# A change to a kernel

A Trainium2 kernel in Tile for eight cores. Each change is traced through the code before it is run; then its result is given, and at the end why.

## The inputs

From the reference program:

~~~python
kernel_name = 'mk_seq_preln_d1_jaxref_r8_d3fe8d'
~~~

The reference program's inputs, by name, type and shape, before any split over the cores:

~~~text
L0_attn_x: bfloat16 [2, 2048, 128]
L0_attn_Wq: bfloat16 [128, 128]
L0_attn_bq: bfloat16 [128]
L0_attn_Wk: bfloat16 [128, 128]
L0_attn_bk: bfloat16 [128]
L0_attn_Wv: bfloat16 [128, 1024]
L0_attn_bv: bfloat16 [1024]
L0_attn_gamma: bfloat16 [128]
L0_attn_beta: bfloat16 [128]
L0_ffn_Wg: bfloat16 [128, 8]
L0_ffn_bg: bfloat16 [8]
L0_ffn_W0: bfloat16 [8, 128, 512]
L0_ffn_b0: bfloat16 [8, 512]
L0_ffn_W1: bfloat16 [8, 128, 512]
L0_ffn_b1: bfloat16 [8, 512]
L0_ffn_W2: bfloat16 [8, 512, 128]
L0_ffn_b2: bfloat16 [8, 128]
~~~

## The kernel

This version passes the check below. Lines that stand in the diff are not repeated here, as marked.

~~~python
import numpy as np
import concourse.bass as bass
import concourse.tile as tile
from concourse import mybir
from concourse.masks import make_identity
F32 = mybir.dt.float32
BF16 = mybir.dt.bfloat16
F16 = mybir.dt.float16
U32 = mybir.dt.uint32
AF = mybir.ActivationFunctionType
OP = mybir.AluOpType
AX = mybir.AxisListType
EPS = 1e-5
SHIFT = 7.0
def input_shard_spec():
    hp = ("core_b", "hbm")
    return {
        "L0_attn_x": ("core_a", None, None),
        "L0_attn_Wq": (None, hp),
        "L0_attn_bq": (hp,),
        "L0_attn_Wk": (None, hp),
        "L0_attn_bk": (hp,),
        "L0_attn_Wv": (None, hp),
        "L0_attn_bv": (hp,),
    }
def kernel(tc, ins, outs):
    nc = tc.nc
    x = ins["L0_attn_x"]
    out = outs[0]
    pe, dve, act, pool, sp = nc.tensor, nc.vector, nc.scalar, nc.gpsimd, nc.sync
    import contextlib
    with contextlib.ExitStack() as st:
        cst = st.enter_context(tc.sbuf_pool(name="cst", bufs=1))
        wrk = st.enter_context(tc.sbuf_pool(name="wrk", bufs=2))
        ppool = st.enter_context(tc.sbuf_pool(name="pp", bufs=6))
        psS = st.enter_context(tc.psum_pool(name="psS", bufs=2))
# ... lines 37 to 60 stand in the diff
        sp.dma_start(out=bvr[:], in_=ins["L0_attn_bv"][:].rearrange("(o c) -> o c", o=1))
        pid = sp.partition_id()
        xrows = x[0][bass.ds((pid % 4) * 512, 512), :]
        w1s = cst.tile([128, 8, 512], BF16, name="w1s")
        w0s = cst.tile([128, 8, 512], BF16, name="w0s")
        w2s = cst.tile([128, 8, 4, 128], BF16, name="w2s")
        w1b = cst.tile([128, 8, 512], BF16, name="w1b")
        w0b = cst.tile([128, 8, 512], BF16, name="w0b")
        W0, W1, W2 = ins["L0_ffn_W0"], ins["L0_ffn_W1"], ins["L0_ffn_W2"]
# ... lines 70 to 88 stand in the diff
        idf = cst.tile([128, 128], F32, name="idf")
# ... lines 90 to 95 stand in the diff
        mhalf = cst.tile([128, 8], F32, name="mhalf")
        ebase = cst.tile([128, 1], F32, name="ebase")
        vall = cst.tile([128, 16, 2, 17], F16, name="vall")
        iota = cst.tile([128, 8], F32, name="iota")
        kT = cst.tile([128, 2048], BF16, name="kT")
        qT = [cst.tile([128, 2048], BF16, name=f"qT{h}") for h in range(2)]
        xff = [cst.tile([128, 128], F32, name=f"xff{u}") for u in range(4)]
        ET = mybir.EngineType
        st.enter_context(tc.manual_schedule(engines={ET.PE, ET.Activation, ET.DVE, ET.Pool}))
# ... lines 105 to 118 stand in the diff
        assert -4.0 * SHIFT / 32.0 == -0.875
        QPAD = float(np.array([0xBF60BF60], dtype=np.uint32).view(np.float32)[0])
        def pad(t, c0, c1, v):
            pool.memset(t[96:128, c0 * 512 : c1 * 512].bitcast(F32), v)
        pad(kT, 0, 1, KPAD)
        pad(qT[0], 0, 1, QPAD)
        pool.memset(oneb[:], 1.0)
        pool.memset(mhalf[:], -0.5)
# ... lines 127 to 132 stand in the diff
        wvl = cst.tile([128, 32], BF16, name="wvl")
        wr3 = cst.tile([128, 2, 96], BF16, name="wr3")
        bq3 = cst.tile([1, 2, 96], BF16, name="bq3")
        wl = cst.tile([128, 3, 96], BF16, name="wl")
        qb = cst.tile([128, 2], F32, name="qb")
        bvb = cst.tile([128, 32], F32, name="bvb")
        xrb = cst.tile([128, 2, 2, 128], F32, name="xrb")
        xT = cst.tile([128, 2048], BF16, name="xT")
        Rb = cst.tile([96, 2048], F32, name="Rb")
        stt_ = cst.tile([128, 16, 6], F32, name="bnst")
        mv = cst.tile([128, 16, 2], F32, name="mv")
        vv = cst.tile([128, 16], F32, name="vv")
        rr = cst.tile([128, 16], F32, name="rr")
# ... lines 146 to 152 stand in the diff
            act.copy(wh[:].rearrange("p a (r c) -> p a r c", r=3), rep)
        def prep_w2():
# ... lines 155 to 162 stand in the diff
                pe.matmul(t[0:96, h : h + 1], wr3[:, h, :], gbb[:],
                          start=(h == 0), stop=False, skip_group_check=True)
                pe.matmul(t[0:96, h : h + 1], bq3[:, h, :], oneb[:],
                          start=False, stop=(h == 1), skip_group_check=True)
        def prep_qb2():
            dve.tensor_copy(qb[0:96, :], wps["q"][0:96, :])
# ... lines 169 to 188 stand in the diff
                    bvb[:, h * 16 : h * 16 + 16].unsqueeze(1).broadcast_to([128, 16, 16]), OP.add)
        def stats(c):
            ns = range(4 * c, 4 * c + 4)
            cs = slice(4 * c, 4 * c + 4)
            for n in ns:
                dve.bn_stats(stt_[:, n, :], xt[:, n, :])
# ... lines 195 to 209 stand in the diff
        def rbc(c, eng):
            rp = psP.tile([128, 512], F32, name="rp", tag="h")
            for k in range(4):
                n = 4 * c + k
                pe.transpose(rp[0:96, k * 128 : k * 128 + 128], rr[:, n : n + 1].broadcast_to([128, 96]), idf[:])
            eng(Rb[:, c * 512 : c * 512 + 512], rp[0:96, :])
        def proj_mm(j, c, ps):
            sl = slice(c * 512, c * 512 + 512)
            pe.matmul(ps[0:96, :], wh[:, j, :], xT[:, sl], start=True, stop=False)
            pe.matmul(ps[0:96, :], wl[:, j, :], xT[:, sl], start=False, stop=True)
        def proj_tmp(c, ps):
            tmp = wrk.tile([96, 512], F32, name="ptmp", tag="ptmp", bufs=3)
            dve.tensor_tensor(tmp[:], ps[0:96, :], Rb[:, c * 512 : c * 512 + 512], OP.mult)
            return tmp
        def proj_hi(j, c, tmp, eng):
            sl = slice(c * 512, c * 512 + 512)
            if j == 0:
                (act.copy if eng is act else eng.tensor_copy)(kT[0:96, sl], tmp[:])
            elif eng is act:
                act.activation(qT[j - 1][0:96, sl], tmp[:], AF.Identity, bias=qb[0:96, j - 1 : j])
            else:
                eng.tensor_scalar(qT[j - 1][0:96, sl], tmp[:], qb[0:96, j - 1 : j], None, OP.add)
        def proj_lo(j, c, tmp, eng):
            sl = slice(c * 512, c * 512 + 512)
            if j == 0:
                eng.tensor_tensor(kT[64:96, sl], tmp[64:96, :], kT[64:96, sl], OP.subtract)
# ... lines 236 to 241 stand in the diff
            tmp = proj_tmp(c, ps)
            proj_hi(j, c, tmp, hi)
            proj_lo(j, c, tmp, lo)
        def vproj(c, tag):
            ns = range(4 * c, 4 * c + 4)
            cs = slice(4 * c, 4 * c + 4)
            vp = psP.tile([128, 4, 32], F32, name="vp", tag=tag)
            for k, n in enumerate(ns):
# ... lines 250 to 255 stand in the diff
        b2f = cst.tile([8, 128], F32, name="b2f")
        b2g = cst.tile([8, 128], F32, name="b2g")
        def prep_expert(e):
            for ws, wb in ((w1s, w1b), (w0s, w0b)):
                pool.tensor_tensor(ws[0:127, e, :], ws[0:127, e, :], wb[0:127, e, :], OP.subtract)
        def prep_gate():
            pool.tensor_tensor(wgf[:], wg[:], wgb[:], OP.subtract)
            pool.tensor_scalar(b2f[:], b2[:], 2.0, None, OP.mult)
            pool.tensor_copy(b2g[:], b2[:])
        P_ = {}
        S_ = {}
        PV = {}
        ST = {}
        def qk(un, st):
            hl, u = un // 2, un % 2
            s = psS.tile([128, 1024], F32, name="S", tag="S")
            for k, (i, c) in enumerate(st):
                o = u * 1024 + c * 512
                pe.matmul(s[:, k * 512 : k * 512 + 512], kT[:, i * 128 : i * 128 + 128], qT[hl][:, o : o + 512], start=True, stop=True)
            S_[(un, tuple(st))] = s
        def ex(un, st):
            s = S_.pop((un, tuple(st)))
            p = ppool.tile([128, 1024], F16, name="p", tag="p")
            act.activation(p[:], s[:], AF.Exp, scale=0.25)
            P_[(un, tuple(st))] = p
        def pvs(un, st, stop=False):
            hl = un // 2
            first = un not in PV
            if first:
                PV[un] = psP.tile([128, 8, 17], F32, name="pvt", tag="pv")
            pv = PV[un]
            p = P_.pop((un, tuple(st)))
            for k, (i, c) in enumerate(st):
                for m in range(4):
                    pe.matmul(pv[:, c * 4 + m, :], p[:, k * 512 + m * 128 : k * 512 + m * 128 + 128], vall[:, i, hl, :],
                              start=(first and k == 0 and m == 0), stop=stop, skip_group_check=True)
        def pre_a(un):
            hl, u = un // 2, un % 2
            pv = PV.pop(un)
            rec = wrk.tile([128, 8], F32, name="rec")
            dve.reciprocal(rec[:], pv[:, :, 16])
            x1 = wrk.tile([128, 128], F32, name="x1")
            x1v = x1[:].rearrange("p (a b) -> p a b", a=8)
            dve.tensor_tensor(x1v, pv[:, :, 0:16], rec[:].unsqueeze(2).broadcast_to([128, 8, 16]), OP.mult)
            dve.tensor_tensor(x1[:], x1[:], xrb[:, hl, u, :], OP.add)
            bs = wrk.tile([128, 6], F32, name="bs")
# ... lines 302 to 326 stand in the diff
            m8 = wrk.tile([128, 8], F32, name="m8")
            i8 = wrk.tile([128, 8], U32, name="i8")
            dve.max(m8[:], lgs[:])
            df = wrk.tile([128, 1], F32, name="df")
            dve.tensor_tensor(df[:], m8[:, 1:2], m8[:, 0:1], OP.subtract)
            e_ = wrk.tile([128, 1], F32, name="ex")
            pool.tensor_tensor(e_[:], ebase[:], df[:], OP.pow)
            dve.max_index(i8[:], m8[:], lgs[:])
            idx = wrk.tile([128, 2], F32, name="idx")
            dve.tensor_copy(idx[:], i8[:, 0:2])
            d["ex"], d["idx"] = e_, idx
        def gate_b(un):
            d = ST[un]
            e_, idx = d["ex"], d["idx"]
            sm = wrk.tile([128, 1], F32, name="sm")
            dve.tensor_scalar(sm[:], e_[:], 1.0, 2.0 if un < 3 else 1.0, OP.add, OP.mult)
            w1 = wrk.tile([128, 1], F32, name="w1")
            dve.reciprocal(w1[:], sm[:])
            w2 = wrk.tile([128, 1], F32, name="w2")
            dve.tensor_tensor(w2[:], w1[:], e_[:], OP.mult)
            c1 = wrk.tile([128, 8], F32, name="c1")
            cc = wrk.tile([128, 8], F32, name="cc")
            dve.tensor_scalar(c1[:], iota[:], idx[:, 0:1], w1[:], OP.is_equal, OP.mult)
# ... lines 350 to 363 stand in the diff
            if big:
                gh = psS.tile([128, 1024], F32, name="S", tag="S")
                g, h = gh[:, 0:512], gh[:, 512:1024]
            else:
                g = psP.tile([128, 512], F32, name="g", tag="g")[:]
                h = psP.tile([128, 512], F32, name="h", tag="h")[:]
            d[("gh", e)] = (g, h)
            for j in range(4):
                pe.matmul(g[:, j * 128 : j * 128 + 128], w1s[:, e, j * 128 : j * 128 + 128], d["xTb"][:], start=(j == 0), stop=(j == 3), skip_group_check=True)
        def ffn_uph(un, e):
            d = ST[un]
            h = d[("gh", e)][1]
            for j in range(4):
                pe.matmul(h[:, j * 128 : j * 128 + 128], w0s[:, e, j * 128 : j * 128 + 128], d["xTb"][:], start=(j == 0), stop=(j == 3), skip_group_check=True)
        def ffn_nl(un, e):
            d = ST[un]
            g, h = d.pop(("gh", e))
            uu = wrk.tile([128, 512], BF16, name="uu")
            if un == 3:
                sl = wrk.tile([128, 512], BF16, name="sl")
                act.activation(sl[:], g, AF.Silu)
                if e % 2 == 1:
                    hc = wrk.tile([128, 512], BF16, name="hc")
                    act.copy(hc[:], h)
                    dve.tensor_tensor(uu[:], sl[:], hc[:], OP.mult)
                else:
                    dve.tensor_tensor(uu[:], sl[:], h, OP.mult)
            else:
                t = wrk.tile([128, 512], F32, name="t")
                act.activation(t[:], g, AF.Tanh, scale=0.5)
                s = wrk.tile([128, 512], F32, name="s")
# ... lines 395 to 406 stand in the diff
                d["res"] = acc
            dve.scalar_tensor_tensor(acc[:], y[:], d["cc"][:, e : e + 1], d["x1"][:], OP.mult, OP.add)
        outr = out[:, :, :].rearrange("b s d -> (b s) d").rearrange("(r h p u) d -> h u p r d", r=8, h=2, u=2)
        def send(un):
            hl, u = un // 2, un % 2
            res = ST[un]["res"]
            ev = cst.tile([128, 8, 128], BF16, name=f"ev{un}")
            with tc.collective(replica_groups=[list(range(8))], shared_outs=[ev[:]], sems=1) as cc:
                (recv,) = cc.sems
                cc.remote_dma_broadcast_einops(ev[:], res[:], remote_sem=recv, repeat="R p f -> S p R f")
                cc.wait_inc(recv, 16, acquire=[ev[:]])
            sp.dma_start(out=outr[hl, u], in_=ev[:])
# ... lines 419 to 585 stand in the diff
~~~

## The check

Each version is built for the chip and then run in the instruction-level simulator with its race detector on. The run must end, and the outputs must be finite and agree with the reference within bounds. A version can fail by a data race, a semaphore race, a deadlock, NaN or inf, wrong values, a read of memory that it has not written, or a refusal by the build. The simulator fills memory that was never written with NaN and refuses most reads of bytes that still belong to an earlier tile. Tile gives a tile its slot at its first write; tiles of one tag take their slots in the order in which the code first writes them, while other ready work may be reordered; a deadlock over slots is found when the kernel is built.

## Change 1, to the kernel above

~~~diff
--- before.py
+++ after.py
@@ -37,24 +37,21 @@
         psP = st.enter_context(tc.psum_pool(name="psP", bufs=1))
         xt = cst.tile([128, 16, 128], BF16, name="xt")
         xsrc = x[0].rearrange("(p n) d -> p n d", n=16)
-        wr = cst.tile([128, 3, 32], BF16, name="wr")
+        wk = cst.tile([128, 32], BF16, name="wk")
+        wq = cst.tile([128, 32], BF16, name="wq")
         wv = cst.tile([128, 256], BF16, name="wv")
         gba = cst.tile([128, 1], BF16, name="gba")
         gbb = cst.tile([128, 1], BF16, name="gbb")
-        bqp = cst.tile([1, 2, 32], BF16, name="bqp")
+        bqr = cst.tile([1, 32], BF16, name="bqr")
         bvr = cst.tile([1, 256], BF16, name="bvr")
         xr = cst.tile([128, 2, 2, 128], BF16, name="xr")
-        dve.memset(wr[:], 0.0)
-        dve.memset(bqp[:], 0.0)
         sp.dma_start(out=xt[:, 0:4, :], in_=xsrc[:, 0:4, :])
-        sp.dma_start(out=wr[:, 0, :], in_=ins["L0_attn_Wk"][:, :])
-        sp.dma_start(out=wr[:, 1, 0:16], in_=ins["L0_attn_Wq"][:, 0:16])
-        sp.dma_start(out=wr[:, 2, 16:32], in_=ins["L0_attn_Wq"][:, 16:32])
         sp.dma_start(out=gba[:], in_=ins["L0_attn_gamma"][:].rearrange("(p o) -> p o", o=1))
+        sp.dma_start(out=wk[:], in_=ins["L0_attn_Wk"][:, :])
+        sp.dma_start(out=wq[:], in_=ins["L0_attn_Wq"][:, :])
         sp.dma_start(out=xt[:, 4:8, :], in_=xsrc[:, 4:8, :])
         sp.dma_start(out=gbb[:], in_=ins["L0_attn_beta"][:].rearrange("(p o) -> p o", o=1))
-        for h in range(2):
-            sp.dma_start(out=bqp[:, h, h * 16 : h * 16 + 16], in_=ins["L0_attn_bq"][h * 16 : h * 16 + 16].rearrange("(o c) -> o c", o=1))
+        sp.dma_start(out=bqr[:], in_=ins["L0_attn_bq"][:].rearrange("(o c) -> o c", o=1))
         sp.dma_start(out=wv[:], in_=ins["L0_attn_Wv"][:, :])
         sp.dma_start(out=xt[:, 8:12, :], in_=xsrc[:, 8:12, :])
         sp.dma_start(out=xt[:, 12:16, :], in_=xsrc[:, 12:16, :])
@@ -70,19 +67,23 @@
         wg = cst.tile([128, 8], BF16, name="wg")
         wgb = cst.tile([128, 8], BF16, name="wgb")
         b2 = cst.tile([8, 128], BF16, name="b2")
-        sp.dma_start(out=w1s[0:127], in_=W1[:, 0:127, :].rearrange("e d h -> d e h"))
-        sp.dma_start(out=w1b[0:127], in_=W1[:, 127:128, :].rearrange("e o h -> o e h").broadcast_to([127, 8, 512]))
-        sp.dma_start(out=w0s[0:127], in_=W0[:, 0:127, :].rearrange("e d h -> d e h"))
-        sp.dma_start(out=w0b[0:127], in_=W0[:, 127:128, :].rearrange("e o h -> o e h").broadcast_to([127, 8, 512]))
-        sp.dma_start(out=w1s[127:128, :, :], in_=ins["L0_ffn_b1"][:, :].unsqueeze(0))
-        sp.dma_start(out=w0s[127:128, :, :], in_=ins["L0_ffn_b0"][:, :].unsqueeze(0))
-        sp.dma_start(out=xr[:], in_=xrows.rearrange("(h p u) d -> p h u d", h=2, u=2))
-        sp.dma_start(out=wg[0:127], in_=ins["L0_ffn_Wg"][0:127, :])
-        dve.memset(wgb[:], 0.0)
-        sp.dma_start(out=wgb[0:127], in_=ins["L0_ffn_Wg"][127:128, :].broadcast_to([127, 8]))
-        sp.dma_start(out=wg[127:128], in_=ins["L0_ffn_bg"][:].unsqueeze(0))
-        sp.dma_start(out=b2[:], in_=ins["L0_ffn_b2"][:, :])
-        sp.dma_start(out=w2s[:], in_=W2[:, :, :].rearrange("e (j p) d -> p e j d", p=128))
+        for k in range(2):
+            es = slice(4 * k, 4 * k + 4)
+            for ws, wb, W in ((w1s, w1b, W1), (w0s, w0b, W0)):
+                sp.dma_start(out=ws[0:127, es], in_=W[es, 0:127, :].rearrange("e d h -> d e h"))
+                sp.dma_start(out=wb[0:127, es], in_=W[es, 127:128, :].rearrange("e o h -> o e h").broadcast_to([127, 4, 512]))
+            if k == 0:
+                sp.dma_start(out=w1s[127:128, :, :], in_=ins["L0_ffn_b1"][:, :].unsqueeze(0))
+                sp.dma_start(out=w0s[127:128, :, :], in_=ins["L0_ffn_b0"][:, :].unsqueeze(0))
+                sp.dma_start(out=xr[:], in_=xrows.rearrange("(h p u) d -> p h u d", h=2, u=2))
+                sp.dma_start(out=wg[0:127], in_=ins["L0_ffn_Wg"][0:127, :])
+                dve.memset(wgb[:], 0.0)
+                sp.dma_start(out=wgb[0:127], in_=ins["L0_ffn_Wg"][127:128, :].broadcast_to([127, 8]))
+                sp.dma_start(out=wg[127:128], in_=ins["L0_ffn_bg"][:].unsqueeze(0))
+                sp.dma_start(out=b2[:], in_=ins["L0_ffn_b2"][:, :])
+        for k in range(2):
+            es = slice(4 * k, 4 * k + 4)
+            sp.dma_start(out=w2s[:, es], in_=W2[es, :, :].rearrange("e (j p) d -> p e j d", p=128))
         scr = cst.tile([128, 1], F32, name="scr")
         zz = cst.tile([128, 512], BF16, name="zz")
         idb = cst.tile([128, 128], BF16, name="idb")
@@ -90,6 +91,7 @@
         amat = cst.tile([128, 128], F32, name="amat")
         gw = cst.tile([128, 128], F32, name="gw")
         wvf = cst.tile([128, 32], F32, name="wvf")
+        gv = cst.tile([128, 32], F32, name="gv")
         bvs = cst.tile([1, 32], F32, name="bvs")
         ones1 = cst.tile([1, 128], F32, name="ones1")
         oneb = cst.tile([1, 1], BF16, name="oneb")
@@ -105,14 +107,15 @@
         dve.memset(idb[:], 0.0)
         pool.affine_select(out=idb[:], in_=idb[:], compare_op=OP.not_equal, fill=1.0, base=0, pattern=[[-1, 128]], channel_multiplier=1)
         dve.memset(scr[:], 1.0)
-        act.activation(scr[:], scr[:], AF.Sqrt)
+        act.activation(scr[:], scr[:], AF.Exp)
         dve.memset(zz[:], 0.0)
         def warm(n, tag):
             wm = psP.tile([128, 512], F32, name="wm", tag=tag)
             for _ in range(n):
                 pe.matmul(wm[:], zz[:, 0:128], zz[:], start=True, stop=True)
-        warm(3, "y")
+        warm(2, "y")
         warm(2, "h")
+        dve.memset(gw[:, 32:96], 0.0)
         dve.tensor_copy(idf[:], idb[:])
         dve.tensor_scalar(amat[:], idf[:], 1.0 / 128.0, None, OP.subtract)
         KPAD = float(np.array([0x3F803F80], dtype=np.uint32).view(np.float32)[0])
@@ -127,6 +130,12 @@
         pool.memset(vall[:], 1.0)
         pool.memset(ones1[:], 1.0)
         pool.memset(ebase[:], 2.718281828459045)
+        pad(qT[0], 1, 2, QPAD)
+        pad(kT, 1, 4, KPAD)
+        for e in range(8):
+            pool.memset(iota[:, e : e + 1], float(e))
+        for u in range(4):
+            pool.memset(xff[u][:, 127:128], 1.0)
         gbf = cst.tile([128, 2], F32, name="gbf")
         wh = cst.tile([128, 3, 96], BF16, name="wh")
         wvh = cst.tile([128, 32], BF16, name="wvh")
@@ -146,7 +155,8 @@
         wps = {}
         def prep_w1():
             dve.tensor_copy(gbf[:, 0:1], gba[:])
-            dve.tensor_scalar(gw[:, 0:96], wr[:].rearrange("p a c -> p (a c)"), gbf[:, 0:1], None, OP.mult)
+            dve.tensor_scalar(gw[:, 0:32], wk[:], gbf[:, 0:1], None, OP.mult)
+            dve.tensor_scalar(gw[:, 32:128].rearrange("p (h c) -> p h c", c=48)[:, :, 0:16], wq[:].rearrange("p (h c) -> p h c", h=2), gbf[:, 0:1], None, OP.mult)
             wps["k"] = psP.tile([128, 128], F32, name="wps", tag="pv")
             pe.matmul(wps["k"][:, 0:96], amat[:], gw[:, 0:96], start=True, stop=True)
             rep = wps["k"][:, 0:96].rearrange("p (a c) -> p a c", a=3).unsqueeze(2).broadcast_to([128, 3, 3, 32])
@@ -155,8 +165,12 @@
             rep = wps["k"][:, 0:96].rearrange("p (a c) -> p a c", a=3).unsqueeze(2).broadcast_to([128, 3, 3, 32])
             dve.tensor_tensor(wl[:].rearrange("p a (r c) -> p a r c", r=3), rep, wh[:].rearrange("p a (r c) -> p a r c", r=3), OP.subtract)
         def prep_qb():
-            pool.tensor_copy(wr3[:].rearrange("p a (r c) -> p a r c", r=3), wr[:, 1:3, :].unsqueeze(2).broadcast_to([128, 2, 3, 32]))
-            pool.tensor_copy(bq3[:].rearrange("p a (r c) -> p a r c", r=3), bqp[:].unsqueeze(2).broadcast_to([1, 2, 3, 32]))
+            pool.memset(wr3[:], 0.0)
+            pool.memset(bq3[:], 0.0)
+            for h in range(2):
+                hs = slice(h * 16, h * 16 + 16)
+                pool.tensor_copy(wr3[:, h].rearrange("p (r c) -> p r c", r=3)[:, :, hs], wq[:, hs].unsqueeze(1).broadcast_to([128, 3, 16]))
+                pool.tensor_copy(bq3[:, h].rearrange("p (r c) -> p r c", r=3)[:, :, hs], bqr[:, hs].unsqueeze(1).broadcast_to([1, 3, 16]))
             t = psP.tile([128, 2], F32, name="qbp", tag="pv")
             wps["q"] = t
             for h in range(2):
@@ -169,20 +183,23 @@
         def prep_v():
             dve.tensor_copy(gbf[:, 1:2], gbb[:])
             dve.tensor_reduce(wvf[:], wv[:].rearrange("p (c k) -> p c k", k=8), AX.X, OP.add)
-            dve.tensor_scalar(gw[:, 96:128], wvf[:], gbf[:, 0:1], None, OP.mult)
+            dve.tensor_scalar(gv[:], wvf[:], gbf[:, 0:1], None, OP.mult)
             t = psP.tile([128, 32], F32, name="wvp", tag="pv")
             wps["v"] = t
-            pe.matmul(t[:], amat[:], gw[:, 96:128], start=True, stop=True)
+            pe.matmul(t[:], amat[:], gv[:], start=True, stop=True)
         def prep_v2():
             t = wps["v"]
             dve.tensor_copy(wvh[:], t[:])
             dve.tensor_tensor(wvl[:], t[:], wvh[:], OP.subtract)
         def prep_bv():
             dve.tensor_reduce(bvs[:], bvr[:].rearrange("p (c k) -> p c k", k=8), AX.X, OP.add)
+        def prep_bv2():
             t = psP.tile([128, 32], F32, name="bvp", tag="y")
+            wps["b"] = t
             pe.matmul(t[:], gbf[:, 1:2].broadcast_to([128, 128]), wvf[:], start=True, stop=False)
             pe.matmul(t[:], ones1[:], bvs[:], start=False, stop=True)
-            dve.tensor_copy(bvb[:], t[:])
+        def prep_bv3():
+            dve.tensor_copy(bvb[:], wps["b"][:])
             for h in range(2):
                 dve.tensor_tensor(
                     xrb[:, h].rearrange("p u (a b) -> p (u a) b", b=16), xr[:, h].rearrange("p u (a b) -> p (u a) b", b=16),
@@ -195,15 +212,9 @@
             for n in ns:
                 dve.bn_aggr(mv[:, n, :], stt_[:, n, :])
             dve.tensor_scalar(vv[:, cs], mv[:, cs, 1], 1.0 + EPS, EPS * EPS, OP.mult, OP.add)
-            if c < 1:
-                act.activation(vv[:, cs], vv[:, cs], AF.Sqrt)
-            else:
-                pool.tensor_tensor(rr[:, cs], vv[:, cs], mhalf[:, 0:4], OP.pow)
-        def rstd(c):
-            cs = slice(4 * c, 4 * c + 4)
-            dve.reciprocal(rr[:, cs], vv[:, cs])
-        def trans(c, eng):
-            th = psP.tile([128, 512], BF16, name="th", tag="g")
+            pool.tensor_tensor(rr[:, cs], vv[:, cs], mhalf[:, 0:4], OP.pow)
+        def trans(c, eng, tag):
+            th = psP.tile([128, 512], BF16, name="th", tag=tag)
             for k in range(4):
                 pe.transpose(th[:, k * 128 : k * 128 + 128], xt[:, 4 * c + k, :], idb[:])
             eng(xT[:, c * 512 : c * 512 + 512], th[:])
@@ -236,6 +247,15 @@
             else:
                 dst = qT[j - 1][32:64, sl]
                 eng.scalar_tensor_tensor(dst, tmp[32:64, :], qb[32:64, j - 1 : j], dst, OP.add, OP.subtract)
+        def proj_a(j, c, tag):
+            ps = psP.tile([128, 512], F32, name="pj", tag=tag)
+            proj_mm(j, c, ps)
+            PT[(j, c)] = proj_tmp(c, ps)
+        def proj_b(j, c, hi, lo):
+            tmp = PT.pop((j, c))
+            proj_hi(j, c, tmp, hi)
+            proj_lo(j, c, tmp, lo)
+        PT = {}
         def proj_all(j, c, tag, hi, lo):
             ps = psP.tile([128, 512], F32, name="pj", tag=tag)
             proj_mm(j, c, ps)
@@ -250,6 +270,10 @@
                 tsl = slice(n * 128, n * 128 + 128)
                 pe.matmul(vp[:, k, :], xT[:, tsl], wvh[:], start=(k == 0), stop=False, skip_group_check=True)
                 pe.matmul(vp[:, k, :], xT[:, tsl], wvl[:], start=False, stop=(k == 3), skip_group_check=True)
+            PT[("v", c)] = vp
+        def vproj_b(c):
+            cs = slice(4 * c, 4 * c + 4)
+            vp = PT.pop(("v", c))
             dve.tensor_tensor(vall[:, cs, :, 0:16], vp[:].rearrange("p k (h c) -> p k h c", h=2),
                               rr[:, cs].unsqueeze(2).unsqueeze(3).broadcast_to([128, 4, 2, 16]), OP.mult)
         wgf = cst.tile([128, 8], F32, name="wgf")
@@ -302,25 +326,23 @@
             m2 = wrk.tile([128, 2], F32, name="m2")
             dve.bn_stats(bs[:], x1[:])
             dve.bn_aggr(m2[:], bs[:])
-            ve = wrk.tile([128, 1], F32, name="ve")
-            dve.tensor_scalar(ve[:], m2[:, 1:2], EPS, None, OP.add)
             rs = wrk.tile([128, 1], F32, name="rs")
-            pool.tensor_tensor(rs[:], ve[:], mhalf[:, 0:1], OP.pow)
+            pool.tensor_scalar(rs[:], m2[:, 1:2], EPS, -0.5, OP.add, OP.pow)
             ST[un] = dict(x1=x1, m2=m2, rs=rs)
-        def pre_b(un):
+        def pre_b(un, tag="y"):
             d = ST[un]
             xn = xff[un]
             dve.tensor_scalar(xn[:, 0:127], d["x1"][:, 0:127], d["m2"][:, 0:1], d["rs"][:], OP.subtract, OP.mult)
-            tp = psP.tile([128, 128], F32, name="tp", tag="y")
+            tp = psP.tile([128, 128], F32, name="tp", tag=tag)
             pe.transpose(tp[:], xn[:], idf[:])
             xTb = wrk.tile([128, 128], BF16, name="xTb")
             xTf = wrk.tile([128, 128], F32, name="xTf")
             dve.tensor_copy(xTb[:], tp[:])
             dve.tensor_copy(xTf[:], tp[:])
             d["xTb"], d["xTf"] = xTb, xTf
-        def gate_a(un):
-            d = ST[un]
-            lg = psP.tile([128, 8], F32, name="lg", tag="y")
+        def gate_a(un, tag="y"):
+            d = ST[un]
+            lg = psP.tile([128, 8], F32, name="lg", tag=tag)
             pe.matmul(lg[:], d["xTf"][:], wgf[:], start=True, stop=True)
             lgs = wrk.tile([128, 8], F32, name="lgs")
             dve.tensor_copy(lgs[:], lg[:])
@@ -350,14 +372,17 @@
             dve.tensor_scalar(cc[:], iota[:], idx[:, 1:2], w2[:], OP.is_equal, OP.mult)
             dve.tensor_tensor(cc[:], cc[:], c1[:], OP.add)
             d["cc"] = cc
-        def gate_c(un):
-            d = ST[un]
-            ct = psP.tile([8, 128], F32, name="ct", tag="y")
+        def gate_c(un, tag="y"):
+            d = ST[un]
+            ct = psP.tile([8, 128], F32, name="ct", tag=tag)
             pe.transpose(ct[:], d["cc"][:], idf[:])
             cts = wrk.tile([8, 128], F32, name="cts")
             dve.tensor_copy(cts[:], ct[:])
-            bp = psP.tile([128, 128], F32, name="bp", tag="y")
-            pe.matmul(bp[:], cts[:], (b2f if un < 3 else b2g)[:], start=True, stop=True)
+            d["cts"] = cts
+        def gate_d(un, tag="y"):
+            d = ST[un]
+            bp = psP.tile([128, 128], F32, name="bp", tag=tag)
+            pe.matmul(bp[:], d["cts"][:], (b2f if un < 3 else b2g)[:], start=True, stop=True)
             dve.tensor_tensor(d["x1"][:], d["x1"][:], bp[:], OP.add)
         def ffn_upg(un, e, big=False):
             d = ST[un]
@@ -395,12 +420,16 @@
                 dve.scalar_tensor_tensor(s[:], t[:], 1.0, g, OP.add, OP.mult)
                 dve.tensor_tensor(uu[:], s[:], h, OP.mult)
             d[("u", e)] = uu
-        def ffn_down(un, e):
+        def ffn_down(un, e, tag="y"):
             d = ST[un]
             uu = d.pop(("u", e))
-            y = psP.tile([128, 128], F32, name="yt", tag="y")
+            y = psP.tile([128, 128], F32, name="yt", tag=tag)
             for j in range(4):
                 pe.matmul(y[:], uu[:, j * 128 : j * 128 + 128], w2s[:, e, j, :], start=(j == 0), stop=(j == 3))
+            d[("y", e)] = y
+        def ffn_acc(un, e):
+            d = ST[un]
+            y = d.pop(("y", e))
             acc = d["x1"]
             if e == 7:
                 acc = cst.tile([128, 128], BF16, name=f"res{un}")
@@ -419,167 +448,188 @@
         acp, dcp = act.copy, dve.tensor_copy
         A = [[(0, 0), (1, 0)], [(2, 0), (3, 0)], [(0, 1), (1, 1)], [(2, 1), (3, 1)]]
         F = [[(i, 0), (i, 1)] for i in range(16)]
-        trans(0, acp)
+        trans(0, acp, "g")
         stats(0)
+        warm(2, "h")
         prep_w1()
-        rstd(0)
+        trans(1, acp, "y")
         rbc(0, acp)
         prep_w2()
-        trans(1, acp)
+        k0 = psS.tile([128, 1024], F32, name="S", tag="S")
+        q0 = psS.tile([128, 1024], F32, name="S", tag="S")
+        proj_mm(0, 0, k0[:, 0:512])
+        proj_mm(1, 0, q0[:, 0:512])
         stats(1)
-        act.activation(scr[:], scr[:], AF.Exp)
-        s0 = psS.tile([128, 1024], F32, name="S", tag="S")
-        proj_mm(0, 0, s0[:, 0:512])
-        proj_mm(1, 0, s0[:, 512:1024])
         prep_qb()
-        tk = proj_tmp(0, s0[:, 0:512])
-        proj_hi(0, 0, tk, dve)
-        tq = proj_tmp(0, s0[:, 512:1024])
+        trans(2, acp, "g")
+        tk = proj_tmp(0, k0[:, 0:512])
+        tq = proj_tmp(0, q0[:, 0:512])
+        proj_hi(0, 0, tk, act)
         prep_qb2()
+        prep_v()
+        proj_hi(1, 0, tq, act)
         proj_lo(0, 0, tk, pool)
-        proj_hi(1, 0, tq, act)
-        trans(2, acp)
-        prep_v()
         proj_lo(1, 0, tq, dve)
-        ps1 = psP.tile([128, 512], F32, name="pj", tag="y")
-        proj_mm(1, 1, ps1)
         rbc(1, acp)
-        trans(3, acp)
+        p1 = psP.tile([128, 512], F32, name="pj", tag="y")
+        proj_mm(1, 1, p1)
         qk(0, A[0])
+        ex(0, A[0])
         qk(0, A[1])
-        ex(0, A[0])
+        trans(3, acp, "g")
         ex(0, A[1])
-        pad(qT[0], 1, 2, QPAD)
-        pad(kT, 1, 4, KPAD)
-        tq = proj_tmp(1, ps1)
+        p2 = psP.tile([128, 512], F32, name="pj", tag="h")
+        proj_mm(0, 1, p2)
+        tq = proj_tmp(1, p1)
+        tk = proj_tmp(1, p2)
         proj_hi(1, 1, tq, dve)
         proj_lo(1, 1, tq, dve)
-        ps1 = psP.tile([128, 512], F32, name="pj", tag="y")
-        proj_mm(0, 1, ps1)
-        tk = proj_tmp(1, ps1)
         proj_hi(0, 1, tk, dve)
         proj_lo(0, 1, tk, pool)
         prep_v2()
         qk(0, A[2])
         ex(0, A[2])
+        qk(0, A[3])
         vproj(0, "g")
-        qk(0, A[3])
         ex(0, A[3])
         stats(2)
+        vproj_b(0)
+        qk(0, F[4])
+        ex(0, F[4])
+        vproj(1, "y")
+        vproj_b(1)
         pvs(0, A[0])
         pvs(0, A[1])
-        vproj(1, "g")
-        qk(0, F[4])
-        ex(0, F[4])
-        pvs(0, A[2])
-        rbc(2, dcp)
-        ps1 = psP.tile([128, 512], F32, name="pj", tag="y")
-        proj_mm(0, 2, ps1)
         qk(0, F[5])
+        rbc(2, acp)
+        p1 = psP.tile([128, 512], F32, name="pj", tag="g")
+        proj_mm(0, 2, p1)
         ex(0, F[5])
-        pvs(0, A[3])
-        tk = proj_tmp(2, ps1)
+        tk = proj_tmp(2, p1)
         proj_hi(0, 2, tk, dve)
         proj_lo(0, 2, tk, pool)
-        vproj(2, "g")
+        pvs(0, A[2])
+        pvs(0, A[3])
         qk(0, F[6])
         ex(0, F[6])
+        stats(3)
+        vproj(2, "y")
+        vproj_b(2)
         pvs(0, F[4])
-        stats(3)
         qk(0, F[7])
         ex(0, F[7])
         pvs(0, F[5])
         qk(0, F[8])
+        rbc(3, acp)
+        p1 = psP.tile([128, 512], F32, name="pj", tag="g")
+        proj_mm(0, 3, p1)
         ex(0, F[8])
-        pvs(0, F[6])
-        rbc(3, dcp)
-        ps1 = psP.tile([128, 512], F32, name="pj", tag="y")
-        proj_mm(0, 3, ps1)
-        tk = proj_tmp(3, ps1)
+        tk = proj_tmp(3, p1)
         proj_hi(0, 3, tk, dve)
         proj_lo(0, 3, tk, pool)
-        vproj(3, "g")
+        pad(qT[0], 2, 4, QPAD)
         prep_gate()
-        pad(qT[0], 2, 4, QPAD)
-        for e in range(8):
-            pool.memset(iota[:, e : e + 1], float(e))
-        for u in range(4):
-            pool.memset(xff[u][:, 127:128], 1.0)
-        prep_expert(0)
-        pad(qT[1], 0, 4, QPAD)
-        prep_expert(1)
+        pvs(0, F[6])
         qk(0, F[9])
-        extra = {9: lambda: proj_all(1, 2, "y", dve, dve), 10: lambda: proj_all(1, 3, "h", dve, dve), 11: prep_bv,
-                 12: lambda: proj_all(2, 0, "g", dve, dve), 13: lambda: proj_all(2, 1, "h", dve, dve),
-                 14: lambda: proj_all(2, 2, "g", dve, dve), 15: lambda: proj_all(2, 3, "h", dve, dve)}
+        vproj(3, "y")
+        vproj_b(3)
         seq = [(un, F[i]) for un in range(4) for i in range(16)]
-        for g in range(9, 16):
-            ex(*seq[g])
-            pvs(*seq[g - 2])
-            qk(*seq[g + 1])
-            if g in extra:
-                extra[g]()
-            if g < 13:
-                prep_expert(g - 7)
-        pvs(*seq[14])
         ev = {}
         def at(g, f, *a):
             ev.setdefault(g, []).append((f, a))
+        at(9, proj_a, 1, 2, "g")
+        at(10, proj_b, 1, 2, dve, dve)
+        at(10, proj_a, 1, 3, "h")
+        at(11, proj_b, 1, 3, dve, dve)
+        at(12, prep_bv)
+        at(13, prep_bv2)
+        at(14, prep_bv3)
+        for e in range(5):
+            at(9 + e, prep_expert, e)
+        at(12, pad, qT[1], 0, 4, QPAD)
+        at(17, prep_expert, 5)
+        at(18, prep_expert, 6)
+        at(21, prep_expert, 7)
+        for c in range(4):
+            g = (15, 17, 33, 35)[c]
+            at(g, proj_a, 2, c, "y")
+            at(g + 1, proj_b, 2, c, dve, dve)
         for un in range(3):
             o = 16 * (un + 1)
             at(o, pre_a, un)
-            at(o + 2, pre_b, un)
-            at(o + 3, gate_a, un)
-            at(o + 4, gate_b, un)
-            at(o + 5, gate_c, un)
+            at(o + 3, pre_b, un)
+            at(o + 4, gate_a, un)
+            at(o + 6, gate_b, un)
+            at(o + 8, gate_c, un)
+            at(o + 9, gate_d, un)
             for e in range(8):
-                at(o + 3 + 2 * e, ffn_upg, un, e)
-                at(o + 3 + 2 * e, ffn_uph, un, e)
-                at(o + 3 + 2 * e, ffn_nl, un, e)
-                at(o + 6 + 2 * e, ffn_down, un, e)
+                at(o + 4 + 2 * e, ffn_upg, un, e)
+                at(o + 4 + 2 * e, ffn_uph, un, e)
+                at(o + 4 + 2 * e, ffn_nl, un, e)
+                at(o + 7 + 2 * e, ffn_down, un, e)
+                at(o + 7 + 2 * e, ffn_acc, un, e)
             at(o + 22, send, un)
-        at(17, prep_expert, 6)
-        at(19, prep_expert, 7)
-        for g in range(16, 64):
+        for g in range(9, 64):
             evs = ev.get(g, [])
             ex(*seq[g])
             for f, a in evs:
                 if f is ffn_upg:
                     f(*a)
+            if g == 9:
+                pvs(*seq[7])
             pvs(*seq[g - 1], stop=(g % 16 == 0))
+            for f, a in evs:
+                if f is pre_a:
+                    f(*a)
             if g + 1 < 64:
                 qk(*seq[g + 1])
             for f, a in evs:
                 if f is ffn_uph:
                     f(*a)
             for f, a in evs:
-                if f not in (ffn_upg, ffn_uph, ffn_nl):
+                if f not in (ffn_upg, ffn_uph, ffn_nl, pre_a):
                     f(*a)
             for f, a in evs:
                 if f is ffn_nl:
                     f(*a)
+        def wsm(n):
+            wm = psP.tile([128, 128], F32, name="wms", tag="pv2")
+            for _ in range(n):
+                pe.matmul(wm[:], zz[:, 0:128], zz[:, 0:128], start=True, stop=True)
+        rest = [x for g in range(64, 80) for x in ev.get(g, [])]
+        def rem(*fs):
+            for f, a in rest:
+                if (f.__name__, a[1] if len(a) > 1 else None) in fs:
+                    f(*a) if f is not ffn_upg else f(*a, True)
         pvs(*seq[63], stop=True)
-        rest = [x for g in range(64, 72) for x in ev.get(g, [])]
+        rem(("ffn_upg", 6), ("ffn_uph", 6))
+        rem(("ffn_upg", 7), ("ffn_uph", 7))
         pre_a(3)
-        for f, a in rest:
-            if f is ffn_upg:
-                f(*a, big=True)
-            else:
-                f(*a)
-        pre_b(3)
+        rem(("ffn_down", 5), ("ffn_acc", 5))
+        rem(("ffn_nl", 6))
+        rem(("ffn_nl", 7))
+        pre_b(3, "h")
+        gate_a(3, "pv")
         ffn_upg(3, 0, True)
         ffn_uph(3, 0)
-        gate_a(3)
+        rem(("ffn_down", 6), ("ffn_acc", 6))
+        rem(("ffn_down", 7), ("ffn_acc", 7))
+        send(2)
+        ffn_nl(3, 0)
+        gate_b(3)
         ffn_upg(3, 1, True)
         ffn_uph(3, 1)
-        ffn_nl(3, 0)
-        gate_b(3)
-        gate_c(3)
+        ffn_nl(3, 1)
+        yt = ("y", "g", "h")
         for e in range(8):
-            ffn_down(3, e)
-            if e + 1 < 8:
-                ffn_nl(3, e + 1)
+            ffn_down(3, e, yt[e % 3])
             if e + 2 < 8:
                 ffn_upg(3, e + 2, True)
                 ffn_uph(3, e + 2)
+                ffn_nl(3, e + 2)
+            ffn_acc(3, e)
+            if e == 2:
+                gate_c(3, "pv")
+            if e == 3:
+                gate_d(3, "pv")
         send(3)
~~~

### Trace

1. Hunks in order.
 - Loads: `wr`, `bqp` become `wk`, `wq`, `bqr`; the two zeroing memsets go.
 - FFN weight DMAs are split into two expert halves.
 - New `gv`; `scr` warms Exp; one warm matmul fewer; new memset of `gw[:, 32:96]`.
 - Pads, `iota` and `xff` ones move to the start of Pool work.
 - `prep_w1`, `prep_qb`, `prep_v` use the new tiles; `prep_bv` is split in three.
 - `stats` uses Pool pow for every chunk; `rstd` goes; `trans` takes a tag.
 - New `proj_a`/`proj_b`, `vproj_b`, `gate_d`, `ffn_acc`; tag arguments are added.
 - `pre_a` folds add and pow into one Pool `tensor_scalar`.
 - The main order, event table and tail are rewritten.

2. Is every column of `gw[:, 0:96]` written before the matmul? The memset covers 32..95, and `gw[:, 0:32]` comes from `wk`. The view `gw[:, 32:128]` with c=48, taken at 0:16, hits 32..47 and 80..95. The old layout had q0 at slot 1 columns 0..15 (32..47) and q1 at slot 2 columns 16..31 (80..95). They are equal, and columns 48..79 are zero. Columns 96..127 had held v, which now lives in `gv`, read under that name by `pe.matmul(t[:], amat[:], gv[:], ...)`.

3. Are `wr3` and `bq3` filled? Each is zeroed on Pool, then for h=0 columns 0:16 and for h=1 columns 16:32 of each of three repeats are copied. Shapes are [128,3,16] and [1,3,16] on both sides. This matches the broadcast of the zero-padded old tiles. All operands are in SBUF, so Pool is allowed; Tile adds the waits.

4. Weight halves: k=0 gives experts 0..3, k=1 gives 4..7. Destination `wb[0:127, es]` is [127,4,512], as is the broadcast source. Row 127 is loaded once for all eight experts. `w2s[:, es]` is [128,4,4,128] on both sides. `prep_expert` 0..4 runs at g=9..13, 5 at 17, 6 at 18, 7 at 21. Unit 0 first uses expert e at 20+2e, so expert 5 is used at 30 and expert 7 at 34. Each is prepared first.

5. Do removed `rstd` or the moved Exp leave `rr` unset? `stats(c)` now writes `rr[:, cs]` for all four chunks from `vv` and `mhalf`, which is memset early. `rbc(c)` and `vproj_b(c)` come after `stats(c)` for c=0..3.

6. The fold `pool.tensor_scalar(rs[:], m2[:, 1:2], EPS, -0.5, OP.add, OP.pow)` gives (var+EPS)^-0.5, as before. Pool `tensor_scalar` and Pool pow each appear elsewhere in the printed code; operands are SBUF F32. The Trainium skill does not say whether the pair with immediates is accepted, so a small doubt stays.

7. PSUM space: `psS` has two slots of 4 KiB, four banks; `psP` tags g, h, y, pv take four. That is eight. `wsm` names a fifth tag `pv2`; is it written? No call to `wsm` appears in the changed tail, so that tile never takes a slot.

8. Prologue slots, one per `psP` tag. "pv": `wps` is read in `prep_w1`/`prep_w2`, then `qbp` is read by `prep_qb2`, then `wvp` by `prep_v2`, then `pvt` first at `pvs(0, A[0])`. Each reader precedes the next writer. "g": `trans` 0, 2, 3, `vproj(0)`, whose `vproj_b(0)` precedes the `proj_mm(0, 2, p1)` on "g". "y": `trans(1)`, p1 read by `proj_tmp(1, p1)`, then `vproj(1)` with `vproj_b(1)`, then 2, then 3. "h": `rbc(1)` is copied before p2, and p2 is read before `rbc(2)`. "S": k0 and q0 fill both slots and `proj_tmp` drains both before `qk(0, A[0])`.

9. Attention data. `qk(0, A[2])` needs qT[0] chunk 1: `proj_hi`/`proj_lo(1, 1)` precede. F[4] needs kT chunk 1: done. F[8] needs chunk 2 and F[12] (emitted at g=11) chunk 3: both projected before the loop. qT[0] chunks 2, 3 finish at g=10, 11; unit 1 starts its qk at g=15. qT[1] chunks 0, 1 finish at 16, 18 against g=31; 2, 3 at 34, 36 against g=47. Its pad is at 12.
 At most five `p` tiles (A0..A3, F4) are alive before `pvs(0, A[0])`, under six.

10. Loop handover: `pvs` has consumed through F[6]; g=9 does seq[7] and then seq[8]; afterwards seq[g-1]. At g=16 seq[15] closes unit 0, `pre_a(0)` reads `pv`, and only g=17 opens unit 1's tile. No tile is skipped or popped twice.

11. Split producers on "y": `prep_bv2` writes at 13 and `prep_bv3` reads at 14; is there a "y" writer between? The next is `proj_a(2,0)` at 15. At 33, `proj_a(2,2)` reads its tile inside the call, then `ffn_down(0,5)` and `ffn_acc(0,5)` follow. `xrb` is ready at 14, before 16.

12. Gate order: `cc` at o+6, first `ffn_acc` at o+7. `gate_d` adds into `x1` at o+9; since accumulation is in place through e=6, any time before e=7 (o+21) is right. `cts` is kept in `d`. `uu` with two slots: e=7 of one unit (o+18, read o+21) and e=0 of the next (o+20); e=6 was read at o+19. That fits.

13. Tail. Events left at 64 or later for unit 2: upg/uph/nl 6 and 7 (64, 66), down/acc 5, 6, 7 (65, 67, 69), send (70). All are called by name once. The two big tiles take the S slots, drained by nl 6 and 7 before `ffn_upg(3, 0, True)`. `uu(2,5)` is read before nl 6. `lg` on "pv" follows `pre_a(3)`'s reads; `tp` on "h" follows nl(2,5) at 62. In the last loop each y tile is accumulated in the same trip, and `gate_d(3)` at e=3 precedes e=7. `x1`, `xTb`, `cc` of unit 3 reuse unit 1's slots, last read by g=53.

14. Send: Pool work for unit 3 (`rs`, `e_`) is issued before `send(2)`, so its receive wait blocks nothing needed ahead of it. All cores issue the same order.

15. Forecast: no fault follows from the printed lines. The riskiest change is the reworked sharing of single-slot PSUM tags, closed by each reader, such as `vproj_b(0)` or `prep_bv3`, standing before the next writer of its tag. The residual doubt is the Pool add-pow form and unseen lines. A pass is expected.

Verdict before the run: it passes the check (chance of passing: 83 in 100).

### Result

The version was refused by the build.

~~~text
AssertionError: tensor_scalar on nc.gpsimd: op0=add and op1=pow must each be one of bypass, add, subtract, mult, max, min, is_equal, is_gt, is_ge, is_le, is_lt, the Pool engine's TENSOR_SCALAR op set (neuron-cc: NCC_IXCG966 "Instruction engine check failed (Pool)"; a bit-vector op pair is a Vector-engine-only form there, NCC_IBIR766). not_equal and the bit-vector ops run on nc.vector.tensor_scalar; divide, pow, mod and abs_max on neither engine's tensor_scalar
~~~

## Trying a fix

Step 6 named this line and left open whether Pool's `tensor_scalar` takes the pair. The message settles it: op0=add is in the Pool set, op1=pow is not, on either engine's `tensor_scalar`. `pool.tensor_tensor` with `OP.pow` stood in the passing kernel, so `ve` must return.

~~~diff
--- before.py
+++ after.py
@@ -328,5 +328,7 @@
             dve.bn_aggr(m2[:], bs[:])
             rs = wrk.tile([128, 1], F32, name="rs")
-            pool.tensor_scalar(rs[:], m2[:, 1:2], EPS, -0.5, OP.add, OP.pow)
+            ve = wrk.tile([128, 1], F32, name="ve")
+            dve.tensor_scalar(ve[:], m2[:, 1:2], EPS, None, OP.add)
+            pool.tensor_tensor(rs[:], ve[:], mhalf[:, 0:1], OP.pow)
             ST[un] = dict(x1=x1, m2=m2, rs=rs)
         def pre_b(un, tag="y"):
~~~

The add runs on the Vector engine and the power is the Pool `tensor_tensor` of the passing kernel, with `mhalf` filled early, so the refusal goes. `ve` costs two slots of 4 bytes per partition before padding, which the earlier kernel also held. The other printed Pool `tensor_scalar` uses only mult. The remaining risk is a second fault in the reordered schedule or the shared PSUM tags, which the build had not reached. Chance of passing: 82 in 100.

The patched version passed the check.

The run confirms that the restored `ve` line and Pool `tensor_tensor` build and pass; nothing was run on a chip. The patch cures the fault for the check, adds no extra order and gives up only the fold in `pre_a`. "`ve` must return" is too strong: the Vector add could write `rs[:]`, and the Pool pow could then work on `rs[:]` in place. No run tested the change's other hunks one by one.

## Why change 1 failed

The op set belongs to the pair of engine and instruction: an op accepted in Pool's `tensor_tensor` may be refused in its `tensor_scalar`. The build's message gives the refusal of pow in `tensor_scalar`; the kernel that passed shows that Pool's `tensor_tensor` takes it. Before the change these lines were protected by leaving the power to a `tensor_tensor`; pow as the only op of a `tensor_scalar` is outside the listed set too: `dve.tensor_scalar(ve[:], m2[:, 1:2], EPS, None, OP.add)` took the sum, and the power had the tensor exponent `mhalf[:, 0:1]`.

On a chip. The build refuses this version, so no program exists and nothing reaches a chip.

The trace in hindsight. Step 6 went wrong. It quoted the failing line, checked the formula and the operand memory, and then reasoned that "Pool `tensor_scalar` and Pool pow each appear elsewhere in the printed code". That joins two separate facts: the other printed Pool `tensor_scalar` uses `OP.mult`, and every earlier printed Pool pow is a `tensor_tensor`, as in `pool.tensor_tensor(e_[:], ebase[:], df[:], OP.pow)`. The printed code also holds a hint: in the printed lines the constant tiles `mhalf` and `ebase` serve only as tensor operands of pow. That is suggestive, not proof; the op list itself stands only in the message. The step named the doubt, and the forecast then gave it a small weight.

Step 14 reaches a harmless conclusion by a false reason. It takes the receive wait as something that could hold up Pool work issued after it. `cc.wait_inc(recv, 16, acquire=[ev[:]])` has no `block_collective=True`, so it only announces the count and holds no engine. This core's later use of `ev` waits for the count, here `sp.dma_start(out=outr[hl, u], in_=ev[:])`. This had no part in the refusal.

The patched version passed with the rest of the change in place, so the forecast of no fault in the PSUM tags and the new order agrees with the run.

To carry over. When an op is moved into another instruction, alone or folded with a second op, check that each op is allowed in that instruction on that engine; the op's use in another instruction there, such as pow in `tensor_tensor`, does not show it.
